# A change to a kernel

A Trainium2 kernel in Tile. Each change is traced through the code before it is run; then its result is given, and at the end why.

## The inputs

From the reference program:

~~~python
kernel_name = 'mk_cond_resid_d4_seqx_r2_0e01d8'
~~~

The reference program's inputs, by name, type and shape:

~~~text
x: float32 [128, 128, 512]
itok_B_0_7: int32 [128]
condB_deltat: float32 [128]
itok_B_0_63: int32 [128]
itok_B_0_8: int32 [128]
L0_cond_weight: float32 [8, 512, 512]
L0_cond_bias: float32 [8, 512]
L1_cond_amplitudes: float32 [64]
L1_cond_frequencies: float32 [64]
L2_cond_W: float32 [64, 512, 512]
L2_cond_b: float32 [64, 512]
L3_cond_W1: float32 [10, 512, 128]
L3_cond_b1: float32 [10, 128]
L3_cond_W2: float32 [10, 128, 512]
L3_cond_b2: float32 [10, 512]
L3_cond_gamma: float32 [10, 512]
L3_cond_beta: float32 [10, 512]
~~~

## The kernel

This version passes the check below.

~~~python
import math
from contextlib import ExitStack
import concourse.bass as bass
import concourse.tile as tile
from concourse import mybir
from concourse.bass import ds
from concourse.masks import make_identity
from concourse._compat import with_exitstack
F32 = mybir.dt.float32
F32R = mybir.dt.float32r
I32 = mybir.dt.int32
AF = mybir.ActivationFunctionType
ALU = mybir.AluOpType
ENG = mybir.EngineType
PSUM = bass.MemoryType.PSUM
P = 128
NB = 128
H = 512
C = 4
F = 64
LW = 2 * H + 1
NSUB = 8
NCAT = 64
NL = 10
LN_EPS = 1e-5
IN_RANGE = "the ids are clamped on the chip, and a slot is a rank among the samples"
@with_exitstack
def kernel_body(
    ctx: ExitStack,
    tc: tile.TileContext,
    xT: bass.AP,
    ids: bass.AP,
    times: bass.AP,
    w0: bass.AP,
    b0: bass.AP,
    w2: bass.AP,
    b2: bass.AP,
    lw_in: bass.AP,
    c2: bass.AP,
    gamma: bass.AP,
    beta: bass.AP,
    out: bass.AP,
):
    nc = tc.nc
    const = ctx.enter_context(tc.tile_pool(name="const", bufs=1))
    dram = ctx.enter_context(tc.tile_pool(name="dram", bufs=1, space=bass.MemoryType.DRAM))
    wraw = ctx.enter_context(tc.tile_pool(name="wraw", bufs=3))
    xin = ctx.enter_context(tc.tile_pool(name="xin", bufs=1))
    ident = const.tile([P, P], F32, name="ident")
    mhalf = const.tile([P, 1], F32, name="mhalf")
    m1T = const.tile([P, NB], F32, name="m1T")
    ccT = const.tile([P, NB, C], F32, name="ccT")
    slot = const.tile([5, NB], I32, name="slot")
    idk = const.tile([NB, 5], I32, name="idk")
    w0s = const.tile([P, NSUB * C * 2 * H], F32R, name="w0s")
    lw = const.tile([P, LW], F32, name="lw")
    gd = const.tile([P, 2, H], F32, name="gd")
    rows_d = dram.tile([NB, H], F32, name="rows_d")
    cs_d = dram.tile([NB, 3, F], F32, name="cs_d")
    gd_d = dram.tile([NL, 2, H], F32, name="gd_d")
    tops = (NB - 1, NSUB - 1, NCAT - 1, NL - 1, 1)
    def diag(w, k, eng=nc.gpsimd):
        blk = bass.AP(tensor=w.tensor, offset=w.offset + 2 * k * P, ap=[list(w.ap[0]), [H + P, 2], [1, P]])
        idn = bass.AP(tensor=ident.tensor, offset=ident.offset, ap=[list(ident.ap[0]), [0, 2], [1, P]])
        eng.tensor_tensor(blk, blk, idn, ALU.add)
    S = [dict() for _ in range(NB + 1)]
    def val_of(j, i, eng):
        return nc.values_load(
            slot[j : j + 1, i : i + 1],
            engines=[eng],
            min_val=0,
            max_val=tops[j],
            skip_runtime_bounds_check_because=IN_RANGE,
        )
    def load_x(i):
        S[i]["x"] = xin.tile([P, C, P], F32, name="x", bufs=2)
        b = val_of(0, i, ENG.SP)
        nc.sync.dma_start(out=S[i]["x"], in_=xT[ds(b, 1)].rearrange("o p c t -> p (o c) t"))
    def load_cs(i):
        S[i]["cs"] = xin.tile([P, 3, F], F32, name="cs", bufs=2)
        nc.sync.dma_start(out=S[i]["cs"], in_=cs_d[i : i + 1].to_broadcast([P, 3, F]))
    def load_w2(i, k):
        w = wraw.tile([P, 2, H], F32, name="w")
        if k == 0:
            S[i]["cat"] = val_of(2, i, ENG.SP)
        nc.sync.dma_start(out=w, in_=w2[ds(S[i]["cat"], 1), k].rearrange("o p c h -> p (o c) h"))
        S[i]["w", k] = w
    def load_row(i):
        S[i]["row"] = xin.tile([P, H], F32, name="row")
        nc.sync.dma_start(out=S[i]["row"], in_=rows_d[i : i + 1].to_broadcast([P, H]))
    def load_b0(i):
        S[i]["b0"] = xin.tile([P, H], F32, name="b0")
        b = val_of(1, i, ENG.SP)
        nc.sync.dma_start(out=S[i]["b0"], in_=b0[ds(b, 1)].to_broadcast([P, H]))
    def turn_sin(i):
        d = S[i]
        d["xs"] = xin.tile([P, C, P], F32, name="xs")
        sn = d["cs"][:, 1:3, :].rearrange("p t f -> p (t f)")
        nc.gpsimd.tensor_tensor(d["xs"], d["x"], bcast(sn, C), ALU.mult)
    def turn_cos(i):
        d = S[i]
        xv = d["x"].rearrange("p c (t f) -> p (c t) f", t=2)
        nc.gpsimd.tensor_tensor(xv, xv, bcast(d["cs"][:, 0, :], 2 * C), ALU.mult)
    def bcast(a, n):
        return bass.AP(tensor=a.tensor, offset=a.offset, ap=[list(a.ap[0]), [0, n], list(a.ap[-1])])
    def turn_sum(i):
        d = S[i]
        xs = d["xs"]
        swp = bass.AP(tensor=xs.tensor, offset=xs.offset + F, ap=[list(xs.ap[0]), [P, C], [-F, 2], [1, F]])
        xv = d["x"].rearrange("p c (t f) -> p c t f", t=2)
        nc.vector.tensor_tensor(xv, xv, swp, ALU.add)
    def xsplit_h(i):
        d = S[i]
        d["xth"] = xin.tile([P, C, P], F32R, name="xth")
        nc.scalar.copy(d["xth"], d["x"])
    def xsplit_l(i):
        d = S[i]
        d["xtl"] = xin.tile([P, C, P], F32R, name="xtl")
        nc.vector.tensor_tensor(d["xtl"], d["x"], d["xth"].bitcast(F32), ALU.subtract)
    lrow = [lw[0:NL, j * H : (j + 1) * H] for j in range(2)]
    NQ = 2 * NSUB
    RING = 7
    WARM, WARM_Q = 11, 11
    with tc.tile_pool(name="pro", bufs=1) as pro, tc.tile_pool(
        name="prop", bufs=1, space=PSUM
    ) as prop, tc.manual_schedule():
        raws = {}
        def ring():
            return pro.tile([P, 2, H], F32, name="w0raw", bufs=RING)
        def w0_load(q):
            raws[q] = ring()
            nc.sync.dma_start(out=raws[q], in_=w0[q // 2, q % 2])
        def w0_part(q):
            return w0s[:, ds(q * 4 * H, 4 * H)].rearrange("p (c t h) -> p c t h", c=2, t=2)
        def w0_high(q):
            diag(raws[q], q % 2, nc.gpsimd if 8 <= q < 13 else nc.vector)
            nc.scalar.copy(w0_part(q)[:, :, 0, :], raws[q])
        def w0_low(q):
            raw, dst = raws.pop(q), w0_part(q)
            eng = nc.gpsimd if q == 4 else nc.vector
            eng.tensor_tensor(dst[:, :, 1, :], raw, dst[:, :, 0, :].bitcast(F32), ALU.subtract)
        idt = pro.tile([NB, 3 + NB], I32, name="idt")
        nc.sync.dma_start(out=idt, in_=ids)
        daf = pro.tile([NB, 1 + 2 * F], F32, name="daf")
        nc.scalar.dma_start(out=daf, in_=times)
        dtc, amp, freq = daf[:, 0:1], daf[:, 1 : 1 + F], daf[:, 1 + F :]
        for q in range(RING):
            w0_load(q)
        iot = pro.tile([P, NB], F32, name="iot")
        nc.gpsimd.iota(iot, [[1, NB]], base=0, channel_multiplier=0, allow_small_or_imprecise_dtypes=True)
        val = pro.tile([NB, 5], F32, name="val")
        nc.gpsimd.iota(val[:, 0:1], [[0, 1]], base=0, channel_multiplier=1, allow_small_or_imprecise_dtypes=True)
        nc.gpsimd.memset(mhalf, -0.5)
        make_identity(nc, ident)
        dtb = pro.tile([NB, F], F32, name="dtb")
        nc.vector.tensor_scalar(dtb, iot[:, 0:F], 0.0, dtc, ALU.mult, ALU.add)
        pw = pro.tile([NB, F], F32, name="pw")
        nc.gpsimd.tensor_tensor(pw, amp, dtb, ALU.pow)
        krow = pro.tile([P, NB], F32, name="krow")
        nc.vector.tensor_scalar(krow, idt[:, 3:], 0, NL - 1, ALU.max, ALU.min)
        nc.vector.scalar_tensor_tensor(krow, krow, float(NB), iot, ALU.mult, ALU.add)
        for j in range(3):
            nc.vector.tensor_scalar(val[:, j + 1 : j + 2], idt[:, j : j + 1], 0, tops[j + 1], ALU.max, ALU.min)
        kcol = pro.tile([NB, 2], F32, name="kcol")
        nc.vector.tensor_scalar(kcol[:, 1:2], val[:, 3:4], float(NB), None, ALU.mult)
        nc.vector.tensor_tensor(kcol[:, 0:1], kcol[:, 1:2], val[:, 0:1], ALU.add)
        cnt = pro.tile([NB, 2], F32, name="cnt")
        for j in range(2):
            less = pro.tile([NB, NB], F32, name="less", bufs=2)
            nc.vector.tensor_scalar(less, krow, kcol[:, j : j + 1], None, ALU.is_lt)
            nc.vector.tensor_reduce(cnt[:, j : j + 1], less, mybir.AxisListType.X, ALU.add)
        hot = pro.tile([NB, NB], F32, name="hot")
        nc.vector.tensor_scalar(hot, iot, cnt[:, 0:1], None, ALU.is_equal)
        nc.vector.tensor_tensor(val[:, 4:5], cnt[:, 0:1], cnt[:, 1:2], ALU.is_equal)
        sp = prop.tile([5, NB], F32, name="sp")
        nc.tensor.matmul(sp, lhsT=val, rhs=hot, start=True, stop=True)
        cp = prop.tile([NB, 5], F32, name="cp")
        nc.tensor.matmul(cp, lhsT=hot, rhs=val, start=True, stop=True)
        ang = pro.tile([NB, F], F32, name="ang")
        kk = pro.tile([NB, F], F32, name="kk")
        red = pro.tile([NB, F], F32, name="red")
        nred = pro.tile([NB, 2, F], F32, name="nred")
        sn = pro.tile([NB, 2, F], F32, name="sn")
        t3 = pro.tile([NB, 3, F], F32, name="t3")
        m1 = pro.tile([NB, 2, F], F32, name="m1")
        csl = pro.tile([NB, 3 * F], F32, name="csl")
        def angles():
            nc.vector.tensor_scalar(ang, freq, dtc, None, ALU.mult)
            magic = 12582912.0
            nc.vector.tensor_scalar(kk, ang, 1.0 / (2.0 * math.pi), magic, ALU.mult, ALU.add)
            nc.vector.tensor_scalar(kk, kk, magic, None, ALU.subtract)
            nc.vector.scalar_tensor_tensor(red, kk, -6.28125, ang, ALU.mult, ALU.add)
            nc.vector.scalar_tensor_tensor(red, kk, -(2.0 * math.pi - 6.28125), red, ALU.mult, ALU.add)
            pim = 3.1415925
            nc.vector.tensor_scalar(red, red, pim, -pim, ALU.min, ALU.max)
            nc.vector.tensor_scalar(nred[:, 0, :], red, -1.0, None, ALU.mult)
            nc.vector.tensor_tensor(nred[:, 0, :], red, nred[:, 0, :], ALU.max)
            nc.vector.tensor_scalar(nred[:, 1, :], nred[:, 0, :], -1.0, math.pi / 2.0, ALU.mult, ALU.add)
        def tables():
            nc.vector.tensor_tensor(t3[:, 1, :], sn[:, 0, :], pw, ALU.mult)
            nc.vector.tensor_tensor(t3[:, 0, :], sn[:, 1, :], pw, ALU.mult)
            nc.vector.tensor_scalar(t3[:, 2, :], t3[:, 1, :], -1.0, None, ALU.mult)
            nc.vector.tensor_scalar(t3[:, 0, :], t3[:, 0, :], 1.0, None, ALU.add)
            nc.vector.tensor_tensor(m1[:, 0, :], t3[:, 0, :], t3[:, 1, :], ALU.subtract)
            nc.vector.tensor_tensor(m1[:, 1, :], t3[:, 0, :], t3[:, 1, :], ALU.add)
        def tables_by_slot():
            rt = prop.tile([P, 3 * F + NB], F32, name="rt")
            cst, mst = rt[:, 0 : 3 * F], rt[:, 3 * F :]
            nc.tensor.matmul(cst, lhsT=hot, rhs=t3.rearrange("p t f -> p (t f)"), start=True, stop=True)
            nc.tensor.matmul(mst, lhsT=m1.rearrange("p t f -> p (t f)"), rhs=hot, start=True, stop=True)
            nc.scalar.copy(csl, cst)
            nc.sync.dma_start(out=cs_d.rearrange("b t f -> b (t f)"), in_=csl)
            nc.scalar.copy(m1T, mst)
        w0_high(0)
        w0_high(1)
        nc.vector.tensor_copy(slot, sp)
        nc.vector.tensor_copy(idk, cp)
        for q in range(NQ):
            if q < 10:
                w0_high(q + 2)
            w0_low(q)
            if 10 <= q < NQ - 2:
                w0_high(q + 2)
            if q + RING < NQ:
                w0_load(q + RING)
            if q == 0:
                angles()
            if q == 2:
                nc.scalar.activation(sn[:, 0, :], red, AF.Sin)
                nc.scalar.activation(sn[:, 1, :], nred[:, 1, :], AF.Sin)
                for j, src in enumerate((beta, c2)):
                    nc.sync.dma_start(out=lrow[j], in_=src)
                nc.sync.dma_start(out=gd_d[:, 0, :], in_=gamma)
            if q == 3:
                tables()
            if q == 4:
                tables_by_slot()
                load_x(0)
                nc.gpsimd.tensor_tensor(lrow[0], lrow[0], lrow[1], ALU.subtract)
            if q == 6:
                load_cs(0)
                nc.sync.dma_start(out=gd_d[:, 1, :], in_=lrow[0])
                load_cs(1)
            if q == 8:
                load_w2(0, 0)
                load_b0(0)
                load_w2(0, 1)
                load_x(1)
            if q == 10:
                for j, (src, k) in enumerate(((b2, 2), (c2, 3))):
                    nc.gpsimd.indirect_dma_start(
                        gd[:, j, :], None, src, bass.IndirectOffsetOnAxis(ap=idk[:, k : k + 1], axis=0)
                    )
                turn_sin(0)
                turn_cos(0)
                nc.gpsimd.tensor_tensor(gd[:, 0, :], gd[:, 0, :], gd[:, 1, :], ALU.add)
                nc.sync.dma_start(out=rows_d, in_=gd[:, 0, :])
                load_row(0)
                turn_sin(1)
                turn_cos(1)
            if q == 11:
                turn_sum(0)
                xsplit_h(0)
            if q == 13:
                xsplit_l(0)
        warm = prop.tile([P, H], F32, name="warm")
        for n in range(WARM):
            nc.tensor.matmul(
                warm, lhsT=w0s[:, ds(WARM_Q * 4 * H, P)], rhs=w0s[:, ds(WARM_Q * 4 * H + H, H)], start=True, stop=True
            )
    act = ctx.enter_context(tc.tile_pool(name="act", bufs=1))
    psum = ctx.enter_context(tc.tile_pool(name="psum", bufs=1, space=PSUM))
    def c2_columns(i):
        tp = psum.tile([P, C, P], F32, name="pt")
        for c in range(C):
            nc.tensor.transpose(tp[:, c, :], gd[:, 1, c * P : (c + 1) * P], ident)
        nc.scalar.mul(ccT.rearrange("p b c -> p c b"), tp, -1.0)
    def load_lw(i):
        d = S[i]
        d["lang"] = val_of(3, i, ENG.SP)
        d["chg"] = val_of(4, i, ENG.SP)
        nc.sync.dma_start(
            out=lw,
            in_=lw_in[ds(d["lang"], 1)].rearrange("o p h -> p (o h)"),
            cond=d["chg"] > 0,
            cond_hint=None if i == 0 else False,
        )
    def load_gd(i):
        d = S[i]
        nc.sync.dma_start(
            out=gd,
            in_=gd_d[ds(d["lang"], 1)].to_broadcast([P, 2, H]),
            cond=d["chg"] > 0,
            cond_hint=None if i == 0 else False,
        )
    def wsplit_h(i, c):
        d = S[i]
        d["wh", c] = act.tile([P, H], F32R, name="wh", bufs=6)
        nc.scalar.copy(d["wh", c], d["w", c // 2][:, c % 2, :])
    def wsplit_l(i, c):
        d = S[i]
        d["wl", c] = act.tile([P, H], F32R, name="wl", bufs=4)
        eng = nc.gpsimd if c == 3 else nc.vector
        eng.tensor_tensor(d["wl", c], d["w", c // 2][:, c % 2, :], d["wh", c].bitcast(F32), ALU.subtract)
    def l0_reg(i):
        S[i]["sub"] = val_of(1, i, ENG.PE)
    def l0(i, lo, hi):
        d = S[i]
        if lo == 0:
            d["p0"] = psum.tile([P, H], F32, name="p0")
        for n in range(lo, hi):
            c, k = divmod(n, 3)
            xa = d["xtl" if k == 2 else "xth"]
            off = (2 * c + (1 if k == 1 else 0)) * H
            nc.tensor.matmul(
                d["p0"],
                lhsT=xa[:, c, :],
                rhs=w0s[:, ds(d["sub"] * (C * 2 * H) + off, H)],
                start=(n == 0),
                stop=(n == 11),
            )
    def x2(i):
        d = S[i]
        d["x2"] = act.tile([P, H], F32, name="x2")
        nc.vector.scalar_tensor_tensor(d["x2"], d["b0"], m1T[:, i : i + 1], d["p0"], ALU.mult, ALU.add)
    def t2(i):
        d = S[i]
        d["pr"] = psum.tile([P, C, P], F32, name="pr")
        for c in range(C):
            nc.tensor.transpose(d["pr"][:, c, :], d["x2"][:, c * P : (c + 1) * P], ident)
    def x2_row(i):
        x2 = S[i]["x2"]
        nc.gpsimd.tensor_tensor(x2, x2, S[i]["row"], ALU.add)
    def x2_h(i):
        d = S[i]
        d["xh"] = act.tile([P, C, P], F32R, name="xh")
        nc.scalar.copy(d["xh"], d["pr"])
    def x2_l(i):
        d = S[i]
        d["xl"] = act.tile([P, C, P], F32R, name="xl")
        nc.vector.tensor_tensor(d["xl"], d["pr"], d["xh"].bitcast(F32), ALU.subtract)
    L2_ORDER = []
    for pair in (0, 1):
        for c in (2 * pair, 2 * pair + 1):
            L2_ORDER += [("xh", "wh", c), ("xh", "wl", c)]
        for c in (2 * pair, 2 * pair + 1):
            L2_ORDER += [("xl", "wh", c)]
    def l2(i):
        d = S[i]
        d["p2"] = psum.tile([P, H], F32, name="p2")
        for n, (xa, wa, c) in enumerate(L2_ORDER):
            nc.tensor.matmul(d["p2"], lhsT=d[xa][:, c, :], rhs=d[wa, c], start=(n == 0), stop=(n == 11))
    def usum(i):
        d = S[i]
        d["u"] = act.tile([P, H], F32, name="u", bufs=3)
        nc.vector.tensor_tensor(d["u"], d["p2"], d["x2"], ALU.add)
    def vrow_of(i):
        u = S[i]["u"]
        nc.gpsimd.tensor_tensor(u, u, gd[:, 1, :], ALU.add)
    def t3(i):
        d = S[i]
        d["pt"] = psum.tile([P, C, P], F32, name="pt")
        for c in range(C):
            nc.tensor.transpose(d["pt"][:, c, :], d["u"][:, c * P : (c + 1) * P], ident)
    def u_t(i):
        d = S[i]
        d["uT"] = act.tile([P, C, P + 1], F32, name="uT")
        nc.scalar.copy(d["uT"][:, :, 0:P], d["pt"])
        nc.gpsimd.tensor_copy(d["uT"][:, :, P], ccT[:, i, :])
    def h1(i):
        d = S[i]
        d["ph"] = psum.tile([P, P + 1], F32, name="ph")
        for c in range(C):
            nc.tensor.matmul(
                d["ph"], lhsT=lw[:, c * P : (c + 1) * P], rhs=d["uT"][:, c, :], start=(c == 0), stop=(c == C - 1)
            )
    def hbias(i):
        d = S[i]
        d["hb"] = act.tile([P, 1], F32, name="hb")
        nc.vector.tensor_tensor(d["hb"], d["ph"][:, P : P + 1], lw[:, 2 * H : 2 * H + 1], ALU.add)
    def relu(i):
        d = S[i]
        d["h"] = act.tile([P, P], F32, name="h")
        nc.scalar.activation(d["h"], d["ph"][:, 0:P], AF.Relu, bias=d["hb"])
    def h2(i):
        d = S[i]
        d["py"] = psum.tile([P, H], F32, name="py", bufs=2)
        nc.tensor.matmul(d["py"], lhsT=d["h"], rhs=lw[:, H : 2 * H], start=True, stop=True)
    def ysum(i):
        d = S[i]
        d["y"] = act.tile([P, H], F32, name="y")
        sm = act.tile([P, 1], F32, name="sm")
        nc.vector.scalar_tensor_tensor(d["y"], d["py"], 0.0, d["u"], ALU.add, ALU.add, accum_out=sm)
        d["nm"] = act.tile([P, 1], F32, name="nm")
        nc.vector.tensor_scalar(d["nm"], sm, -1.0 / H, None, ALU.mult)
    def square(i):
        d = S[i]
        d["vs"] = act.tile([P, 1], F32, name="vs")
        nc.scalar.activation(d["py"], d["y"], AF.Square, bias=d["nm"], accum_out=d["vs"])
    def rstd(i):
        d = S[i]
        va = act.tile([P, 1], F32, name="va")
        nc.gpsimd.tensor_scalar(va, d["vs"], 1.0 / H, LN_EPS, ALU.mult, ALU.add)
        d["rs"] = act.tile([P, 1], F32, name="rs")
        nc.gpsimd.tensor_tensor(d["rs"], va, mhalf, ALU.pow)
    def scaled(i):
        d = S[i]
        d["o"] = act.tile([P, H], F32, name="o")
        nc.vector.scalar_tensor_tensor(d["o"], d["y"], d["nm"], gd[:, 0, :], ALU.add, ALU.mult)
    def final(i):
        d = S[i]
        nc.vector.scalar_tensor_tensor(d["o"], d["o"], d["rs"], d["u"], ALU.mult, ALU.add)
    def store(i):
        b = val_of(0, i, ENG.SP)
        nc.sync.dma_start(out=out[ds(b, 1)].rearrange("o p h -> (o p) h"), in_=S[i]["o"])
    OPS = {
        "cs": (load_cs, 2), "x": (load_x, 2), "w2.0": (load_w2, 1, 0), "w2.1": (load_w2, 1, 1),
        "b0": (load_b0, 1), "row": (load_row, 0), "lw": (load_lw, -2), "gd": (load_gd, -2), "store": (store, -3),
        "sin0": (turn_sin, 1), "cos0": (turn_cos, 1), "sin": (turn_sin, 2), "cos": (turn_cos, 2), "sum": (turn_sum, 1), "xth": (xsplit_h, 1), "xtl": (xsplit_l, 0),
        "reg": (l0_reg, 1), "l0.a": (l0, 0, 0, 2), "l0.b": (l0, 0, 2, 12), "x2": (x2, 0),
        "t2": (t2, -1), "xh": (x2_h, -1), "xl": (x2_l, -1), "x2row": (x2_row, -1),
        "wh0": (wsplit_h, 0, 0), "wh1": (wsplit_h, 0, 1), "wh2": (wsplit_h, 0, 2), "wh3": (wsplit_h, 0, 3),
        "wl0": (wsplit_l, 0, 0), "wl1": (wsplit_l, 0, 1), "wl2": (wsplit_l, 0, 2), "wl3": (wsplit_l, -1, 3),
        "l2": (l2, -1), "u": (usum, -1), "t3": (t3, -1),
        "uT": (u_t, -2), "h1": (h1, -2), "hb": (hbias, -2), "relu": (relu, -2),
        "h2": (h2, -3), "y": (ysum, -3), "sq": (square, -3), "o": (scaled, -3), "v": (vrow_of, -3),
        "rs": (rstd, -3), "fin": (final, -3), "ccT": (c2_columns, -1),
    }
    STEP = (
        "t2 cs uT xtl x xh l0.a h2 lw xl wl3 w2.0 x2row row wh0 wh1 l2 y sq o v rs gd wh2 wl0 sum sin cos u wh3 "
        "fin store wl1 w2.1 l0.b xth x2 b0 h1 hb relu wl2 reg t3"
    )
    ORDER = {
        0: "l0.a l0.b wh0 wh1 wl0 wl1 w2.0 wh2 wh3 x2 sum cs x wl2 w2.1 b0 xth reg",
        1: STEP.replace("t2 cs", "t2 ccT").replace("x2row", "x2row sin0 cos0 cs"),
        NB: "t2 uT xh h2 lw xl wl3 x2row l2 y sq o h1 hb relu v rs gd u t3 fin store",
        NB + 1: "uT h2 lw h1 y hb relu sq o v rs gd fin store",
        NB + 2: "h2 y sq o v rs fin store",
    }
    with tc.manual_schedule():
        l0_reg(0)
        for a in range(NB + 3):
            for name in ORDER.get(a, STEP).split():
                f, k, *args = OPS[name]
                if 0 <= a + k < NB:
                    f(a + k, *args)
            if a >= 3:
                S[a - 3].clear()
def kernel(**inputs):
    import numpy as _np
    import concourse.bacc as _bacc
    import concourse.tile as _tile
    from concourse import mybir as _mybir
    from concourse.bass_utils import run_bass_kernel_spmd as _run
    def parts(a):
        n, k, m = a.shape
        return a.reshape(n, k // P, P, m).transpose(0, 2, 1, 3)
    def halves(a):
        n, k, m = a.shape
        return a.reshape(n, 2, 2, P, m).transpose(0, 1, 3, 2, 4)
    g = {k: _np.asarray(v) for k, v in inputs.items()}
    ids = [g[k] for k in ("itok_B_0_7", "itok_B_0_63", "itok_B_0_8")]
    by_sample = [g["L1_cond_amplitudes"], g["L1_cond_frequencies"]]
    even_first = g["x"].reshape(NB, F, 2, H).transpose(0, 3, 2, 1).reshape(NB, H, P)
    data = {
        "xT": parts(even_first),
        "ids": _np.concatenate([_np.stack(ids, axis=1), _np.broadcast_to(ids[2], (NB, NB))], axis=1),
        "times": _np.concatenate(
            [g["condB_deltat"][:, None]] + [_np.broadcast_to(a, (NB, F)) for a in by_sample], axis=1
        ),
        "w0": halves(g["L0_cond_weight"].transpose(0, 2, 1)),
        "b0": g["L0_cond_bias"],
        "w2": halves(g["L2_cond_W"]),
        "b2": g["L2_cond_b"],
        "lw_in": _np.concatenate(
            [parts(g["L3_cond_W1"]).reshape(NL, P, H), g["L3_cond_W2"], g["L3_cond_b1"][:, :, None]], axis=2
        ),
        "c2": g["L3_cond_b2"],
        "gamma": g["L3_cond_gamma"],
        "beta": g["L3_cond_beta"],
    }
    nc = _bacc.Bacc("TRN2", target_bir_lowering=False, num_devices=1)
    arrays, args = {}, []
    for name, a in data.items():
        a = _np.ascontiguousarray(a)
        arrays[f"in_{name}_dram"] = a
        args.append(
            nc.dram_tensor(f"in_{name}_dram", a.shape, _mybir.dt.from_np(a.dtype), kind="ExternalInput").ap()
        )
    args.append(nc.dram_tensor("out_0_dram", (NB, P, H), F32, kind="ExternalOutput").ap())
    with _tile.TileContext(nc) as tc:
        kernel_body(tc, *args)
    r = _run(nc, [arrays], core_ids=[0])
    return r.results[0]["out_0_dram"].reshape(NB, 2, F, H).transpose(0, 2, 1, 3).reshape(NB, P, H)
~~~

## The check

Each version is built for the chip and then run in the instruction-level simulator with its race detector on. The run must end, and the outputs must be finite and agree with the reference within bounds. A version can fail by a data race, a semaphore race, a deadlock, NaN or inf, wrong values, a read of memory that it has not written, or a refusal by the build. The simulator fills memory that was never written with NaN and refuses most reads of bytes that still belong to an earlier tile. Tile gives a tile its slot at its first write; tiles of one tag take their slots in the order in which the code first writes them, while other ready work may be reordered; a deadlock over slots is found when the kernel is built. The race detector takes semaphore waits and drains, with what follows from them, as order. Queue order serves between TensorE's matmuls and transposes, except in the row-tile case below; on another engine it does not order a compute instruction's write after an earlier compute instruction's read, whatever the distance. It also counts as data races, when nothing orders them, two engines on one PSUM bank and 32-partition quadrant, reads included; two matmuls from different row tiles of one tiling mode into one bank and quadrant; and two Pool instructions in which different Q7 cores both read or both write the same 16 partitions, the cores being counted from each operand's start partition. A wait on an engine's compute instruction covers its earlier compute instructions. Most reads of SBUF or PSUM bytes last written under another tensor's name are refused, padding included.

## Change 1, to the kernel above

~~~diff
--- before.py
+++ after.py
@@ -120,7 +120,7 @@
     lrow = [lw[0:NL, j * H : (j + 1) * H] for j in range(2)]
     NQ = 2 * NSUB
     RING = 7
-    WARM, WARM_Q = 11, 11
+    WARM, WARM_Q = 10, 12
     with tc.tile_pool(name="pro", bufs=1) as pro, tc.tile_pool(
         name="prop", bufs=1, space=PSUM
     ) as prop, tc.manual_schedule():
@@ -211,16 +211,21 @@
             nc.scalar.copy(csl, cst)
             nc.sync.dma_start(out=cs_d.rearrange("b t f -> b (t f)"), in_=csl)
             nc.scalar.copy(m1T, mst)
+        def gather(j, src, k):
+            nc.gpsimd.indirect_dma_start(
+                gd[:, j, :], None, src, bass.IndirectOffsetOnAxis(ap=idk[:, k : k + 1], axis=0)
+            )
         w0_high(0)
         w0_high(1)
         nc.vector.tensor_copy(slot, sp)
         nc.vector.tensor_copy(idk, cp)
         for q in range(NQ):
-            if q < 10:
+            if q < 12:
                 w0_high(q + 2)
             w0_low(q)
-            if 10 <= q < NQ - 2:
-                w0_high(q + 2)
+            if q == 13:
+                w0_high(14)
+                w0_high(15)
             if q + RING < NQ:
                 w0_load(q + RING)
             if q == 0:
@@ -246,11 +251,10 @@
                 load_b0(0)
                 load_w2(0, 1)
                 load_x(1)
+            if q == 9:
+                gather(0, b2, 2)
             if q == 10:
-                for j, (src, k) in enumerate(((b2, 2), (c2, 3))):
-                    nc.gpsimd.indirect_dma_start(
-                        gd[:, j, :], None, src, bass.IndirectOffsetOnAxis(ap=idk[:, k : k + 1], axis=0)
-                    )
+                gather(1, c2, 3)
                 turn_sin(0)
                 turn_cos(0)
                 nc.gpsimd.tensor_tensor(gd[:, 0, :], gd[:, 0, :], gd[:, 1, :], ALU.add)
@@ -258,11 +262,10 @@
                 load_row(0)
                 turn_sin(1)
                 turn_cos(1)
-            if q == 11:
+            if q == 13:
                 turn_sum(0)
                 xsplit_h(0)
-            if q == 13:
-                xsplit_l(0)
+        xsplit_l(0)
         warm = prop.tile([P, H], F32, name="warm")
         for n in range(WARM):
             nc.tensor.matmul(
~~~

### Trace

1. The hunks, in order.
 - `WARM, WARM_Q = 10, 12`: count and column base of the warm-up matmuls, which read `w0s` and write PSUM tile `warm`.
 - New helper `gather(j, src, k)`: an indirect DMA from the Pool queue into `gd[:, j, :]`, with offsets in `idk[:, k]`.
 - The guard `q < 10` becomes `q < 12`. The late `w0_high(q + 2)` for 10..13 goes, and `w0_high(14)`, `w0_high(15)` come after `w0_low(13)`. Tag `w0raw` (7 slots) and `w0s` are touched.
 - `gather(0, b2, 2)` moves to q == 9; `gather(1, c2, 3)` stays at q == 10.
 - `turn_sum(0)` and `xsplit_h(0)` move from q == 11 to q == 13, and `xsplit_l(0)` moves behind the loop. Tags `xs`, `x`, `xth`, `xtl`.

2. Does each part still get exactly one high split, before its low split? Before the loop: 0 and 1. Trip q=0 gives 2, q=5 gives 7, q=9 gives 11, q=10 gives 12, q=11 gives 13. Trip 12 gives none. Trip 13 runs `w0_low(13)`, then 14 and 15. Trips 14 and 15 run `w0_low(14)` and `w0_low(15)`. All sixteen occur once. `raws.pop(q)` happens only in `w0_low`, so `raws[14]` and `raws[15]` still exist at trip 13.

3. Is each raw tile loaded before its diagonal is added? Loads 0..6 precede the loop, and trip q loads q+7: part 12 at q=5, 13 at q=6, 14 at q=7, 15 at q=8. The earliest new uses are 12 at q=10 and 13 at q=11. The ring reuses the slot of part q only after `w0_low(q)`, which stands above `w0_load(q + RING)` in the same trip. Part 14 takes the slot of part 7 and part 15 that of part 8, both already low-split. No load occurs past q=8, so holding 14 and 15 longer blocks nobody.

4. `xs` comes from `xin` with one slot. Trip 10 issues `turn_sin(0)` and then `turn_sin(1)`, both on Pool. The second needs the slot of the first, whose last reader is `turn_sum(0)` on Vector, now at q=13. Can Vector, before reaching it, wait for Pool work queued behind `turn_sin(1)`? The Vector work in between is diag 13 and low 11 at q=11, low 12 at q=12, then low 13, diag 14 and diag 15 at q=13. Low 12 needs the Scalar copy of part 12, which needs the Pool diagonal of part 12 (`8 <= q < 13`). That diagonal is issued at the head of trip 10, ahead of both `turn_sin` calls. Parts 13, 14 and 15 use Vector for the diagonal. The only Pool low split is part 4. Behind `turn_sin(1)` Pool holds just `turn_cos(1)` in the prologue, which none of these Vector instructions reads.

5. The same cycle through Scalar or SP? Scalar after trip 10 has copies 13, 14, 15 and then the `xth` copy. Copy 13 follows Vector diag 13, and copies 14 and 15 follow Vector diags 14 and 15, all issued ahead of `turn_sum(0)`. The `xth` copy follows `turn_sum(0)`. None waits for `turn_sin(1)`. SP has `rows_d` and `load_row(0)` in trip 10, which depend on the Pool add of `gd`, itself ahead of `turn_sin(1)`. There are no SP loads in trips 11 to 15. The wait on the slot resolves.

6. The moved gather. Pool order is now diag 11, gather 0, diag 12, gather 1, sin 0, cos 0, add, sin 1, cos 1. `idk` is written by `nc.vector.tensor_copy(idk, cp)` before the loop; columns 2 and 3 both lie inside its five. Gather 0 writes `gd[:, 0, :]` and gather 1 writes `gd[:, 1, :]`, 512 floats each, disjoint. Does the add see landed data? The Trainium skill page "DMA: Bandwidth & Descriptors" says only the full completion count shows that data has landed; the add names both halves as operands, so its tracked dependence waits for both completions. Nothing else touches `gd` before trip 9; `gd_d` is a different DRAM tile. The arguments equal the old pairs `(b2, 2)` and `(c2, 3)`.

7. Does diag 12 behind gather 0 stall into a cycle? Gather 0 needs only `idk` and the DRAM input. Copy 12 on Scalar waits for diag 12, and Vector low 10 needs copy 10, issued earlier on Scalar. No loop.

8. The sample-0 chain: `load_x(0)` at q=4, `load_cs(0)` at q=6, sin and cos at q=10, sum and `xth` at q=13, `xtl` after q=15. `xtl` reads `x` and `xth`; both exist, and no second `xth` is written before step a=0, where `xth` for sample 1 follows `l0.a l0.b`. `xtl(0)` is first read by `l0(0, 0, 2)`, issued later. `load_x(2)` in a=0 takes the slot of `x(0)`; its readers, `xth` and `xtl` of sample 0, are already issued, so that release is reachable. Tag `xtl` is written for sample 1 only in a=1, behind all of `l0(0)`.

9. The warm-up. Base 12 * 2048 = 24576. `lhsT` covers 24576..24703, in the high half of part 12; `rhs` covers 25088..25599, in its low half for c=0. `w0_high(12)` and `w0_low(12)` write both before the matmuls in code. The width of `w0s` is 32768, so this is in bounds. The output is [128, 512] fp32, one 2 KiB bank, each matmul with `start=True`; the skill page "PSUM — Partial Sum Buffer" gives that flag's effect as clear and overwrite, and nobody reads `warm`. All ten run on TensorE with the full row tile, so queue order serves. `prop` still has four one-bank tiles: `sp`, `cp`, `rt`, `warm`.

10. After the prologue, `act` and `psum` may reuse memory of `pro` and `prop`. The last `pro` users are lows 14 and 15 on Vector, issued before any main-loop write, and they depend on nothing in the main loop. `l0` reads `w0s` at a register offset, so it depends on all parts; the last writer is low 15, in the prologue. No tile has grown and no operand has a new engine or dtype.

11. Weighing: the arithmetic is the same on every element; only issue order and the unread warm-up change. The riskiest new access is `turn_sin(1)` holding Pool until `turn_sum(0)` at q=13; it closes because `w0_high(q + 2)` at the head of trip 10 puts the last Pool diagonal, part 12, ahead of it. No race, stale read or cycle was found, so the forecast is that the version passes.

Verdict before the run: it passes the check (chance of passing: 93 in 100).

### Result

The version passed the check.

## Why change 1 passed

A near version read memory that it had not written, or went out of bounds:

~~~text
RuntimeError: Attempt to read data for sbuf tensor w0s_72 (id: 12) accessed memory that's uninitialized
~~~

From that version to this one:

~~~diff
--- before.py
+++ after.py
@@ -221,5 +221,5 @@
         nc.vector.tensor_copy(idk, cp)
         for q in range(NQ):
-            if q < 11:
+            if q < 12:
                 w0_high(q + 2)
             w0_low(q)
~~~

The risky place is the split schedule of `w0s`. The prologue used to make high parts 12 to 15 behind the low split of trips 10 to 13. Now `if q < 12:` makes 12 and 13 at the heads of trips 10 and 11, and `if q == 13:` makes 14 and 15. With 0 and 1 made before the loop, all sixteen high parts exist, each before its own `w0_low(q)`.

The near version had `if q < 11:`. Its loop made parts 2 to 12, and the block at q == 13 made 14 and 15, so nobody called `w0_high(13)`. That call holds the only `nc.scalar.copy(w0_part(q)[:, :, 0, :], raws[q])` for the part. `w0_low(13)` then subtracts `dst[:, :, 0, :].bitcast(F32)`, which nothing had written. The message names uninitialized `w0s_72`, not the instruction; `w0_low(13)` is likely the reader, as no other high part is missing. The diagonal of part 13 would be missing too.

The deciding rule is the check's, repeated by the message: most reads of unwritten memory are refused, the one here among them. In the kernel before change 1 the second guard, `if 10 <= q < NQ - 2:`, supplied part 13. The simulator pass does not settle behaviour on the chip.

The trace in hindsight. The forecast was right. Step 2 decided it: it checks that every part gets its high split, sampling the early trips and naming the late ones, with "q=11 gives 13", exactly the trip that the near version loses. Step 3 adds that raw part 13 is loaded at q=6 and that 14 and 15 keep their slots safely. One sentence of step 8 is false: `l0(0, 0, 2)` runs n = 0 and 1, where k is 0 and 1, so it reads only `xth`; `xtl(0)` is first read at n = 2, in `l0(0, 2, 12)`. That read is also issued after `xsplit_l(0)`, so the step's conclusion holds. The pass settles for the simulator that the build finds no slot cycle (steps 4, 5 and 7) and that no race or stale read is reported in the order used. The chip was not run.

To carry over. When a loop guard is moved and part of its range is peeled into a special trip, list every index that the producer covers and match it with the consumer of the same index, especially at the seam between guard and peeled trip.
